# A change to a kernel

A Trainium2 kernel in raw Bass. Each change is traced through the code before it is run; then its result is given, and at the end why.

## The inputs

The reference program's inputs, by name, type and shape:

~~~text
x: float32 [2, 512, 128]
ctx_1024: float32 [2, 77, 128]
fside_BxSxS2_0: float32 [2, 512, 77]
mask_BxSxS2_ik1: int32 [2, 512, 77]
g_xattn: float32 [1]
g_ffn: float32 [1]
L0_xattn_wq_k: float32 [128, 128]
L0_xattn_wq_b: float32 [128]
L0_xattn_wk_k: float32 [128, 128]
L0_xattn_wk_b: float32 [128]
L0_xattn_wv_k: float32 [128, 128]
L0_xattn_wv_b: float32 [128]
L0_xattn_wo_k: float32 [128, 128]
L0_xattn_wo_b: float32 [128]
L0_ffn_ln_gamma: float32 [128]
L0_ffn_ln_beta: float32 [128]
L0_ffn_router_w: float32 [128, 8]
L0_ffn_gate_up_w: float32 [8, 128, 1024]
L0_ffn_down_w: float32 [8, 512, 128]
L0_ffn_shared_gate_up_w: float32 [128, 256]
L0_ffn_shared_down_w: float32 [128, 128]
~~~

## The kernel

This version passes the check below. Parts that the changes do not touch are left out, as marked.

~~~python
from contextlib import ExitStack
import concourse.bass as bass
from concourse import mybir
ALU = mybir.AluOpType
ACT = mybir.ActivationFunctionType
F32 = mybir.dt.float32
F32R = mybir.dt.float32r
BF16 = mybir.dt.bfloat16
I32 = mybir.dt.int32
U32 = mybir.dt.uint32
AX_X = mybir.AxisListType.X
def gated_block(nc, x, ctx_in, group_prob, mask, g_xattn, g_ffn, wq, bq, wk, bk, wv, bv, wo, bo,
                ln_gamma, ln_beta, router_w, gate_up_w, down_w, sh_gate_up_w, sh_down_w, out):
    P = 128
    B, S, D = x.shape
    S2 = ctx_in.shape[1]
    KP = S2 + S2 % 2
    H, DH = 16, D // 16
    G = 4
    HG = H // G
    TPB = S // P
    NT = B * TPB
    TOK = B * S
    E, F = down_w.shape[0], down_w.shape[1]
    FS = sh_down_w.shape[0]
    FC = F // P
    TOPK = 2
    PAIRS = TOPK * NT
    SLOT_TILES = TOK * TOPK // P + E - 1
    JC = SLOT_TILES + SLOT_TILES % 2
    EPS = 1e-5
    SP = 3 * P // G
    QSCALE = float(DH) ** -0.5
    assert D == P and FS == P and H == G * HG and HG * KP <= 512
    x_tiles = x.rearrange("b (t p) d -> p (b t) d", p=P)
    gp_tiles = group_prob.rearrange("b (t p) k -> p (b t) k", p=P)
    mask_tiles = mask.rearrange("b (t p) k -> p (b t) k", p=P)
    out_tiles = out.rearrange("b (t p) d -> p (b t) d", p=P)
    normed_dram = nc.dram_tensor("normed_rows", (TOK, D), F32, kind="Internal").ap()
    chosen_dram = nc.dram_tensor("chosen_rows", (TOPK * TOK + SLOT_TILES * P, D), F32, kind="Internal").ap()
    with ExitStack() as ctx:
        def sb(name, shape, dt=F32):
            return ctx.enter_context(nc.sbuf_tensor(name, shape, dt))
        attention = ExitStack()
        def at(name, shape, dt=F32):
            return attention.enter_context(nc.sbuf_tensor(name, shape, dt))
        def sem(name):
            return ctx.enter_context(nc.semaphore(name))
        quad = ctx.enter_context(nc.psum_tensor("banks0to3", [P, 4, 512], F32))
        bank = [quad[:, i, :] for i in range(4)] + \
            [ctx.enter_context(nc.psum_tensor(f"bank{i}", [P, 512], F32))[:] for i in range(4, 8)]
        x_sb = sb("x_sb", [P, NT, D])
        wo_sb = sb("wo_sb", [P, D])
        col_sb = sb("col_sb", [P, 2])
        gates_sb = sb("gates_sb", [P, 2])
# ... lines 56 to 60 left out
        ident = sb("ident", [P, P])
        ident_r = sb("ident_r", [P, P], F32R)
        earlier = sb("earlier", [P, P], BF16)
        ones = sb("ones", [P, P], BF16)
        upto = sb("upto", [P, E, E])
        iota_i = sb("iota_i", [P, P], I32)
# ... lines 67 to 71 left out
        neghalf = sb("neghalf", [P, NT])
        z_sb = sb("z_sb", [P, NT, D])
        zT = sb("zT", [P, TOK])
        tanh_g = sb("tanh_g", [P, 2])
        xb = sb("xb", [P, NT, D])
        x1 = sb("x1", [P, NT, D])
        ctx_sb = at("ctx_sb", [S2, B, D])
        gp_sb = at("gp_sb", [P, NT, S2])
        mask_sb = at("mask_sb", [P, NT, S2], I32)
        wq_sb, wk_sb, wv_sb = (at(n, [P, D]) for n in ("wq_sb", "wk_sb", "wv_sb"))
        wq3 = at("wq3", [P, G, 3, P // G])
        wk3 = at("wk3", [P, G, 3, P // G])
        bq_sb = at("bq_sb", [SP, G])
        bk_sb = at("bk_sb", [SP, G])
        bv_sb = at("bv_sb", [S2, D])
        bo_sb = at("bo_sb", [P, D])
        part_i = at("part_i", [SP, HG], I32)
        part_b = at("part_b", [SP, HG], I32)
        headsel = at("headsel", [SP, HG])
        stats = at("stats", [P, NT, 6])
        meanvar = at("meanvar", [P, NT, 2])
        veps = at("veps", [P, NT])
        rstd = at("rstd", [P, NT])
        q_stack = at("q_stack", [SP, G, TOK], F32R)
        ctxT = at("ctxT", [P, B, S2])
        k_full = at("k_full", [SP, G, B, S2])
        k_hi = at("k_hi", [SP, G, B, S2], F32R)
        k_stack = at("k_stack", [SP, G, B, HG, KP], F32R)
        v_pad = at("v_pad", [S2, B, G, HG, HG, DH])
        neg = at("neg", [P, NT, S2])
        neg_hi = at("neg_hi", [P, NT, KP], F32R)
        neg_lo = at("neg_lo", [P, NT, KP], F32R)
        bo_g = at("bo_g", [P, D])
# ... lines 105 to 177 left out
        chosen = sb("chosen", [P, TOPK, NT, D])
        sum1 = xb
        result = x_sb
        names = """x_in0 x_in1 ctx_in kv_in q_in col_in bias_in gp_in mask_in small_in sh_in gate_in
            w_in const iota_s headsel_s ident_s identr_s
            stats_s mv_s veps_s rstd_s z_s zT_ps zT_sb q_ps qhi_s qlo_s
            ctxT_ps ctxT_sb wq3_s wk3_s k_ps kf_s khi_s klo_s ks_s kz_s v_ps vz_s v_s neg_s negz_s neghi_s neglo_s tanh_s bog_s xb_s hotr_s
            score_s max_s shift_s exp_s prob_s pt_ps pt_sb o_ps r_ps r_sb sum_s rsum_s rwide_s
            att_s y_ps x1_s st2_s mv2_s ve2_s rs2_s ve3_s rs3_s rr_s z2_s z2_out x2_ps x2_s
            log_ps dstep gap_s egap_s member_s rank_ps cnt_ps vals_s list_ps list_s expert_s
# ... lines 188 to 193 left out
        def _(sp):
            sp.dma_start(x_sb[:, 0:TPB, :], x_tiles[:, 0:TPB, :]).then_inc(s["x_in0"], 16)
            sp.dma_start(wq_sb[:], wq).then_inc(s["q_in"], 16)
            sp.dma_start(x_sb[:, TPB:NT, :], x_tiles[:, TPB:NT, :]).then_inc(s["x_in1"], 16)
            sp.dma_start(gp_sb[:], gp_tiles).then_inc(s["gp_in"], 16)
            sp.dma_start(wo_sb[:], wo).then_inc(s["small_in"], 16)
            sp.dma_start(router_sb[:], router_w).then_inc(s["small_in"], 16)
            sp.dma_start(shgu_sb[:], sh_gate_up_w).then_inc(s["sh_in"], 16)
            sp.dma_start(shdown_sb[:], sh_down_w).then_inc(s["sh_in"], 16)
            for e in range(E):
                sp.dma_start(gu_sb[:, e * 2 * F:(e + 1) * 2 * F], gate_up_w[e]).then_inc(s["w_in"], 16)
                sp.dma_start(down_sb[:, e * FC * D:(e + 1) * FC * D].rearrange("p (c d) -> p c d", c=FC),
                             down_w[e].rearrange("(c p) d -> p c d", p=P)).then_inc(s["w_in"], 16)
            sp.wait_ge(s["z2_s"], NT)
            sp.dma_start(normed_dram.rearrange("(t p) d -> p t d", p=P), z2[:]).then_inc(s["z2_out"], 16)
            sp.wait_ge(s["scat_s"], 16 * SLOT_TILES)
            sp.dma_start(chosen[:], chosen_dram[0:TOPK * TOK, :].rearrange("(k t p) d -> p k t d", k=TOPK, p=P))\
                .then_inc(s["chosen_s"], 16)
            sp.wait_ge(s["result_s"], 1)
            sp.dma_start(out_tiles, result[:]).then_inc(s["out_s"], 16)
            sp.wait_ge(s["out_s"], 16)
        @block.gpsimd
        def _(pool):
            pool.memset(neghalf[:], -0.5).then_inc(s["const"], 1)
            pool.memset(ident[:], 0.0).then_inc(s["const"], 1)
            pool.wait_ge(s["const"], 2)
            pool.affine_select(out=ident[:], in_=ident[:], compare_op=ALU.not_equal, fill=1.0, base=0,
                               pattern=[[-1, P]], channel_multiplier=1).then_inc(s["ident_s"], 1)
            pool.iota(part_i[:], [[0, HG]], base=0, channel_multiplier=1).then_inc(s["iota_s"], 1)
            pool.iota(iota_i[:], [[1, P]], base=0, channel_multiplier=0).then_inc(s["iota_s"], 1)
            pool.wait_ge(s["veps_s"], 1)
            pool.tensor_tensor(rstd[:], veps[:], neghalf[:], ALU.pow).then_inc(s["rstd_s"], 1)
            pool.memset(v_pad[:], 0.0).then_inc(s["vz_s"], 1)
            pool.memset(k_stack[:, :, :, :, S2:KP].bitcast(F32), 0.0).then_inc(s["kz_s"], 1)
            pool.iota(row_i[:], [[TOK, TOPK], [P, NT]], base=0, channel_multiplier=1).then_inc(s["iota_s"], 1)
            pool.iota(dump_i[:], [[P, JC]], base=TOPK * TOK, channel_multiplier=1).then_inc(s["iota_s"], 1)
            pool.memset(ones[:], 1.0).then_inc(s["const"], 1)
            pool.memset(earlier[:], 1.0).then_inc(s["const"], 1)
# ... lines 232 to 234 left out
                               pattern=[[1, P]], channel_multiplier=-1).then_inc(s["const"], 1)
            pool.affine_select(out=upto[:], in_=upto[:], compare_op=ALU.is_ge, fill=0.0, base=0,
                               pattern=[[1, E], [-1, E]], channel_multiplier=0).then_inc(s["const"], 1)
            pool.wait_ge(s["bog_s"], 1)
            pool.wait_ge(s["x_in0"], 16)
            pool.wait_ge(s["x_in1"], 16)
            pool.tensor_tensor(xb[:], x_sb[:], bo_g[:].rearrange("p (a d) -> p a d", a=1).to_broadcast([P, NT, D]),
                               ALU.add).then_inc(s["xb_s"], 1)
            pool.wait_ge(s["gp_in"], 16)
            for t in range(NT):
                u = t % 2
# ... lines 246 to 262 left out
            def scatter(j):
                pool.wait_ge(s["yy_s"], j + 1)
                pool.indirect_dma_start(chosen_dram, bass.IndirectOffsetOnAxis(ap=sidx[:, j:j + 1], axis=0),
                                        y_all[:, j, :], None).then_inc(s["scat_s"], 16)
# ... lines 267 to 272 left out
        @block.scalar
        def _(act):
            act.dma_start(ctx_sb[:], ctx_in.rearrange("b k d -> k b d")).then_inc(s["ctx_in"], 16)
            act.dma_start(wk_sb[:], wk).then_inc(s["kv_in"], 16)
            act.dma_start(wv_sb[:], wv).then_inc(s["kv_in"], 16)
            act.dma_start(bv_sb[:], bv.rearrange("(a d) -> a d", a=1).to_broadcast([S2, D])).then_inc(s["kv_in"], 16)
            for dst, v in ((bk_sb, bk), (bq_sb, bq)):
                for a in range(3):
                    with nc.allow_non_contiguous_dma(reason="a bias on the partitions of its rows"):
                        act.dma_start(dst[32 * a:32 * a + 32, :], v.rearrange("(g r) -> r g", g=G))\
                            .then_inc(s["bias_in"], 16)
            act.dma_start(mask_sb[:], mask_tiles).then_inc(s["mask_in"], 16)
            act.dma_start(gates_sb[:, 0:1], g_xattn.rearrange("(a d) -> a d", a=1).to_broadcast([P, 1])).then_inc(s["gate_in"], 16)
            act.dma_start(gates_sb[:, 1:2], g_ffn.rearrange("(a d) -> a d", a=1).to_broadcast([P, 1])).then_inc(s["gate_in"], 16)
            for n, v in enumerate((ln_gamma, ln_beta)):
                act.dma_start(col_sb[:, n:n + 1], v.rearrange("(d a) -> d a", a=1)).then_inc(s["col_in"], 16)
            act.dma_start(bo_sb[:], bo.rearrange("(a d) -> a d", a=1).to_broadcast([P, D])).then_inc(s["gate_in"], 16)
            def evac(dst, src):
                return act.activation(dst, src, ACT.Copy)
            def thrice(dst, src):
                return act.activation(dst[:], src[:].rearrange("p (g a r) -> p g a r", g=G, a=1)
                                      .to_broadcast([P, G, 3, P // G]), ACT.Copy)
            act.wait_ge(s["kv_in"], 48)
            thrice(wk3, wk_sb).then_inc(s["wk3_s"], 1)
            act.wait_ge(s["ctxT_ps"], 1)
            evac(ctxT[:], bank[2][:, 0:B * S2].rearrange("p (b k) -> p b k", b=B)).then_inc(s["ctxT_sb"], 1)
            act.wait_ge(s["q_in"], 16)
            thrice(wq3, wq_sb).then_inc(s["wq3_s"], 1)
            for b in range(B):
                act.wait_ge(s["zT_ps"], b + 1)
                evac(zT[:, b * S:(b + 1) * S], bank[4 + b]).then_inc(s["zT_sb"], 1)
                if b == 0:
                    act.wait_ge(s["bias_in"], 96)
                for g in range(G):
                    act.wait_ge(s["q_ps"], b * G + g + 1)
                    act.activation(q_stack[:, g, b * S:(b + 1) * S], bank[g][0:SP, :], ACT.Identity,
                                   bias=bq_sb[:, g:g + 1]).then_inc(s["qhi_s"], 1)
            act.wait_ge(s["gate_in"], 48)
            act.activation(tanh_g[:], gates_sb[:], ACT.Tanh).then_inc(s["tanh_s"], 1)
            def exp_tile(t):
                u = t % 2
                act.wait_ge(s["shift_s"], t + 1)
                if t >= 2:
                    act.wait_ge(s["prob_s"], t - 1)
                    act.wait_ge(s["sum_s"], t - 1)
                act.activation(expd[:, u], shifted[:, u], ACT.Exp).then_inc(s["exp_s"], 1)
            def back_tile(t):
                u = t % 2
                for i in range(HG):
                    act.wait_ge(s["pt_ps"], HG * t + i + 1)
                    if i == 0 and t >= 2:
                        act.wait_ge(s["o_ps"], t - 1)
                    evac(probT[0:S2, u, i], bank[4 + i % 2][0:S2, :].rearrange("p (g q) -> p g q", g=G))\
                        .then_inc(s["pt_sb"], 1)
                act.wait_ge(s["r_ps"], t + 1)
                if t >= 2:
                    act.wait_ge(s["att_s"], t - 1)
                evac(rsumT[:, u], bank[6 + u][:, P:2 * P]).then_inc(s["r_sb"], 1)
            for t in range(NT + 2):
                if t >= 2:
                    back_tile(t - 2)
                if t < NT:
                    exp_tile(t)
            for b in range(B):
                act.wait_ge(s["x2_ps"], b + 1)
                act.activation(x2T[:, b * S:(b + 1) * S], bank[b], ACT.Identity, bias=col_sb[:, 1:2],
                               scale=col_sb[:, 0:1]).then_inc(s["x2_s"], 1)
            act.wait_ge(s["gap_s"], 1)
            act.activation(egap[:], gap[:], ACT.Exp).then_inc(s["egap_s"], 1)
# ... lines 342 to 345 left out
            def silu_tile(j, u):
                act.wait_ge(s["clip_s"], j + 1)
                act.activation(silu[:, u], gate[:, u], ACT.Silu).then_inc(s["silu_s"], 1)
            def hidT_tile(j, u):
                act.wait_ge(s["hT_ps"], j + 1)
                evac(hidT[:, u], bank[6]).then_inc(s["hT_s"], 1)
            def y_tile(j, u):
                act.wait_ge(s["yy_ps"], j + 1)
                act.activation(y_all[:, bass.ds(j, 1), :].rearrange("p a d -> p (a d)"), bank[7][:, 0:D],
                               ACT.Copy, scale=wslot[:, bass.ds(j, 1)]).then_inc(s["yy_s"], 1)
# ... lines 356 to 372 left out
        def _(pe):
            pe.wait_ge(s["ident_s"], 1)
            pe.wait_ge(s["ctx_in"], 16)
            for b in range(B):
                m = pe.transpose(bank[2][:, b * S2:(b + 1) * S2], ctx_sb[:, b, :], ident[0:S2, 0:S2])
            m.then_inc(s["ctxT_ps"], 1)
            pe.wait_ge(s["ctxT_sb"], 1)
            pe.wait_ge(s["kv_in"], 48)
            pe.wait_ge(s["wk3_s"], 1)
            for g in range(G):
                m = pe.matmul(bank[4 + g // 2][0:SP, (g % 2) * B * S2:(g % 2 + 1) * B * S2],
                              wk3[:, g].rearrange("p a r -> p (a r)"),
                              ctxT[:].rearrange("p b k -> p (b k)"), start=True, stop=True)
            m.then_inc(s["k_ps"], 1)
            for b in range(B):
                m = pe.matmul(bank[6 + b][0:S2, 0:D], ctxT[:, b, :], wv_sb[:], start=True, stop=True)
            m.then_inc(s["v_ps"], 1)
            pe.wait_ge(s["kf_s"], 1)
            for b in range(B):
                pe.wait_ge(s["z_s"], TPB * (b + 1))
                for t in range(TPB):
                    m = pe.transpose(bank[4 + b][:, t * P:(t + 1) * P], z_sb[:, b * TPB + t, :], ident[:])
                m.then_inc(s["zT_ps"], 1)
            pe.wait_ge(s["wq3_s"], 1)
            for b in range(B):
                pe.wait_ge(s["zT_sb"], b + 1)
                for g in range(G):
                    if b > 0:
                        pe.wait_ge(s["qlo_s"], (b - 1) * G + g + 1)
                        pe.wait_ge(s["qhi_s"], (b - 1) * G + g + 1)
                    pe.matmul(bank[g][0:SP, :],
                              wq3[:, g].rearrange("p a r -> p (a r)"),
                              zT[:, b * S:(b + 1) * S], start=True, stop=True).then_inc(s["q_ps"], 1)
            def scores(t):
                b = t // TPB
                if t == 0:
                    pe.wait_ge(s["identr_s"], 1)
                    pe.wait_ge(s["neglo_s"], 1)
                    pe.wait_ge(s["neghi_s"], 1)
                    pe.wait_ge(s["negz_s"], 2)
                    pe.wait_ge(s["ks_s"], G)
                    pe.wait_ge(s["kz_s"], 1)
                    pe.wait_ge(s["qlo_s"], B * G)
                    pe.wait_ge(s["qhi_s"], B * G)
                else:
                    pe.wait_ge(s["shift_s"], t)
                for g in range(G):
                    dst = bank[g][:, 0:HG * KP]
                    for n, part in enumerate((neg_hi, neg_lo)):
                        pe.matmul(dst, ident_r[:], part[:, t:t + 1, :].to_broadcast([P, HG, KP]),
                                  start=(n == 0), stop=False)
                    m = pe.matmul(dst, q_stack[:, g, t * P:(t + 1) * P],
                                  k_stack[:, g, b].rearrange("p i k -> p (i k)"), start=False, stop=True)
                m.then_inc(s["score_s"], 1)
            def attend(t):
                b, u = t // TPB, t % 2
                pe.wait_ge(s["prob_s"], t + 1)
                if t == 0:
                    pe.wait_ge(s["zT_sb"], B)
                    pe.wait_ge(s["v_s"], B * HG)
                def turn(i):
                    k = HG * t + i
                    if k >= 2:
                        pe.wait_ge(s["pt_sb"], k - 1)
                    for g in range(G):
                        m = pe.transpose(bank[4 + i % 2][0:S2, g * P:(g + 1) * P], prob[:, u, G * g + i, :], ident[:])
                    m.then_inc(s["pt_ps"], 1)
                def weigh(i):
                    pe.wait_ge(s["pt_sb"], HG * t + i + 1)
                    if i == 0 and t >= 2:
                        pe.wait_ge(s["x1_s"], t - 1)
                    for g in range(G):
                        m = pe.matmul(bank[6 + u][32 * g:32 * g + 32, 0:P],
                                      v_pad[:, b, g, i].rearrange("p a d -> p (a d)"), probT[0:S2, u, i, g, :],
                                      start=(i == 0), stop=(i == HG - 1))
                    return m
                turn(0)
                turn(1)
                for i in range(HG):
                    m = weigh(i)
                    if i + 2 < HG:
                        turn(i + 2)
                m.then_inc(s["o_ps"], 1)
                pe.wait_ge(s["rwide_s"], t + 1)
                pe.transpose(bank[6 + u][:, P:2 * P], rsum_wide[:, u].rearrange("p h d -> p (h d)"), ident[:])\
                    .then_inc(s["r_ps"], 1)
            def project(t):
                pe.wait_ge(s["att_s"], t + 1)
                if t == 0:
                    pe.wait_ge(s["small_in"], 32)
                pe.matmul(bank[6 + t % 2][:, 2 * P:2 * P + D], attT[:, t % 2], wo_sb[:], start=True, stop=True).then_inc(s["y_ps"], 1)
            for t in range(NT + 3):
                if t < NT:
                    scores(t)
                if 2 <= t < NT + 2:
                    attend(t - 2)
                if t >= 3:
                    project(t - 3)
            for b in range(B):
                pe.wait_ge(s["z2_s"], TPB * (b + 1))
                for t in range(TPB):
                    m = pe.transpose(bank[b][:, t * P:(t + 1) * P], z2[:, b * TPB + t, :], ident[:])
# ... lines 475 to 570 left out
        def _(dve):
            steps = [0]
            def step(ins):
                steps[0] += 1
                ins.then_inc(s["dstep"], 1)
                dve.wait_ge(s["dstep"], steps[0])
            def layer_stats(b, src, st, mv, name_st):
                for t in range(b * TPB, (b + 1) * TPB):
                    dve.bn_stats(st[:, t, :], src[:, t, :]).then_inc(s[name_st], 1)
                for t in range(b * TPB, (b + 1) * TPB):
                    dve.wait_ge(s[name_st], t + 1)
                    dve.bn_aggr(mv[:, t, :], st[:, t, :]).then_inc(s["mv_s"], 1)
            for b in range(B):
                dve.wait_ge(s[f"x_in{b}"], 16)
                layer_stats(b, x_sb, stats, meanvar, "stats_s")
            dve.wait_ge(s["mv_s"], NT)
            dve.tensor_scalar(veps[:], meanvar[:, :, 1], EPS, None, ALU.add).then_inc(s["veps_s"], 1)
            dve.memset(neg_hi[:, :, S2:KP].bitcast(F32), 0.0).then_inc(s["negz_s"], 1)
            dve.memset(neg_lo[:, :, S2:KP].bitcast(F32), 0.0).then_inc(s["negz_s"], 1)
            dve.wait_ge(s["mask_in"], 16)
            step(dve.tensor_scalar(neg[:], mask_sb[:], -1.0, 1e9, ALU.add, ALU.mult))
            dve.tensor_copy(neg_hi[:, :, 0:S2], neg[:]).then_inc(s["neghi_s"], 1)
            dve.wait_ge(s["neghi_s"], 1)
            dve.tensor_tensor(neg_lo[:, :, 0:S2], neg[:], neg_hi[:, :, 0:S2].bitcast(F32), ALU.subtract)\
                .then_inc(s["neglo_s"], 1)
            dve.wait_ge(s["ident_s"], 1)
            dve.tensor_copy(ident_r[:], ident[:]).then_inc(s["identr_s"], 1)
            dve.wait_ge(s["rstd_s"], 1)
            for t in range(NT):
                dve.tensor_scalar(z_sb[:, t, :], x_sb[:, t, :], meanvar[:, t, 0:1], rstd[:, t:t + 1],
                                  ALU.subtract, ALU.mult).then_inc(s["z_s"], 1)
            dve.wait_ge(s["iota_s"], 2)
            step(dve.tensor_scalar(part_b[:], part_i[:], 3, HG - 1, ALU.logical_shift_right, ALU.bitwise_and))
            step(dve.tensor_tensor(headsel[:], part_b[:], iota_i[0:SP, 0:HG], ALU.is_equal))
            dve.wait_ge(s["k_ps"], 1)
            dve.wait_ge(s["bias_in"], 96)
            for g in range(G):
                m = dve.tensor_scalar(k_full[:, g], bank[4 + g // 2][0:SP, (g % 2) * B * S2:(g % 2 + 1) * B * S2]
                                      .rearrange("p (b k) -> p b k", b=B), bk_sb[:, g:g + 1], QSCALE,
                                      ALU.add, ALU.mult)
            m.then_inc(s["kf_s"], 1)
            dve.wait_ge(s["kf_s"], 1)
            low = slice(2 * P // G, SP)
            dve.tensor_copy(k_hi[low], k_full[low]).then_inc(s["khi_s"], 1)
            dve.wait_ge(s["khi_s"], 1)
            dve.tensor_tensor(k_full[low], k_full[low], k_hi[low].bitcast(F32), ALU.subtract).then_inc(s["klo_s"], 1)
            dve.wait_ge(s["klo_s"], 1)
            for g in range(G):
                for b in range(B):
                    m = dve.tensor_tensor(k_stack[:, g, b, :, 0:S2],
                                          k_full[:, g, b:b + 1, :].to_broadcast([SP, HG, S2]),
                                          headsel[:].rearrange("p (i a) -> p i a", a=1).to_broadcast([SP, HG, S2]),
                                          ALU.mult)
                m.then_inc(s["ks_s"], 1)
            dve.wait_ge(s["v_ps"], 1)
            dve.wait_ge(s["kv_in"], 48)
            dve.wait_ge(s["vz_s"], 1)
            for b in range(B):
                for i in range(HG):
                    dve.tensor_tensor(
                        v_pad[:, b, :, i, i, :],
                        bank[6 + b][0:S2, 0:D].rearrange("p (g i d) -> p g i d", g=G, i=HG)[:, :, i, :],
                        bv_sb[:].rearrange("p (g i d) -> p g i d", g=G, i=HG)[:, :, i, :], ALU.add)\
                        .then_inc(s["v_s"], 1)
            mid = slice(P // G, 2 * P // G)
            for b in range(B):
                for g in range(G):
                    dve.wait_ge(s["qhi_s"], b * G + g + 1)
                    q_mid = q_stack[mid, g, b * S:(b + 1) * S]
                    dve.scalar_tensor_tensor(out=q_mid, in0=bank[g][mid, :], scalar=bq_sb[mid, g:g + 1],
                                             in1=q_mid.bitcast(F32), op0=ALU.add, op1=ALU.subtract)\
                        .then_inc(s["qlo_s"], 1)
            dve.wait_ge(s["tanh_s"], 1)
            dve.wait_ge(s["gate_in"], 48)
            dve.tensor_scalar(bo_g[:], bo_sb[:], tanh_g[:, 0:1], None, ALU.mult).then_inc(s["bog_s"], 1)
            def soft_sum(t):
                u = t % 2
                dve.wait_ge(s["exp_s"], t + 1)
                dve.tensor_reduce(sums[:, u, :], expd[:, u], AX_X, ALU.add).then_inc(s["sum_s"], 1)
                dve.wait_ge(s["sum_s"], t + 1)
                dve.reciprocal(rsum[:, u, :], sums[:, u, :]).then_inc(s["rsum_s"], 1)
                dve.wait_ge(s["rsum_s"], t + 1)
                if t >= 2:
                    dve.wait_ge(s["r_ps"], t - 1)
                dve.tensor_copy(rsum_wide[:, u], rsum[:, u, :].rearrange("p (h a) -> p h a", a=1)
                                .to_broadcast([P, H, DH])).then_inc(s["rwide_s"], 1)
# ... lines 657 to 668 left out
            def stats_2(t):
                dve.wait_ge(s["x1_s"], t + 1)
                dve.bn_stats(stats2[:, t, :], x1[:, t, :]).then_inc(s["st2_s"], 1)
            score_view = quad[:, :, 0:HG * KP].rearrange("p g (i k) -> p g i k", i=HG)[:, :, :, 0:S2]
            def by_group(ap):
                return ap.rearrange("p (g i) k -> p g i k", g=G)
            for t in range(NT + 4):
# ... lines 676 to 681 left out
                if t < NT:
# ... lines 683 to 689 left out
                    dve.tensor_tensor(by_group(shifted[:, u]), score_view,
                                      by_group(top[:, u, :].rearrange("p (h a) -> p h a", a=1).to_broadcast([P, H, S2])),
                                      ALU.subtract).then_inc(s["shift_s"], 1)
                if 1 <= t < NT + 1:
                    soft_sum(t - 1)
            stats_2(NT - 1)
            for t in range(NT):
                dve.wait_ge(s["st2_s"], t + 1)
                dve.bn_aggr(meanvar2[:, t, :], stats2[:, t, :]).then_inc(s["mv2_s"], 1)
            dve.wait_ge(s["mv2_s"], NT)
            dve.tensor_scalar(veps2[:], meanvar2[:, :, 1], EPS, None, ALU.add).then_inc(s["ve2_s"], 1)
            dve.wait_ge(s["rs2_s"], 1)
            step(dve.tensor_tensor(rr[:], rstd2[:], rstd2[:], ALU.mult))
# ... lines 703 to 800 left out
            def rows_copy(j, u):
                dve.wait_ge(s["xgT_ps"], j + 1)
                if not isinstance(j, int) or j > 1:
                    dve.wait_ge(s["gu_ps"], (j - 1) * 2)
                dve.tensor_scalar(xgT[:, u], bank[0][:, 0:P], col_sb[:, 0:1], col_sb[:, 1:2], ALU.mult, ALU.add)\
                    .then_inc(s["xgT_s"], 1)
            def clip_tile(j, u):
                dve.wait_ge(s["gu_ps"], j * 2 + 1)
                if not isinstance(j, int) or j > 1:
                    dve.wait_ge(s["silu_s"], j - 1)
                dve.tensor_scalar(gate[:, u], bank[2 + u], -10.0, 10.0, ALU.max, ALU.min).then_inc(s["clip_s"], 1)
            def hid_tile(j, u):
                dve.wait_ge(s["silu_s"], j + 1)
                dve.wait_ge(s["gu_ps"], j * 2 + 2)
                if not isinstance(j, int) or j > 1:
                    dve.wait_ge(s["hT_ps"], j - 1)
                dve.tensor_tensor(hid[:, u], bank[4 + u], silu[:, u], ALU.mult).then_inc(s["hid_s"], 1)
            rows_copy(0, 0)
            rows_copy(1, 1)
            clip_tile(0, 0)
            hid_tile(0, 0)
# ... lines 822 to 835 left out
_INS = ['x', 'ctx_1024', 'fside_BxSxS2_0', 'mask_BxSxS2_ik1', 'g_xattn', 'g_ffn', 'L0_xattn_wq_k', 'L0_xattn_wq_b',
# ... lines 837 to 839 left out
def kernel(**inputs):
# ... lines 841 to 846 left out
    for name in _INS:
        a = _np.ascontiguousarray(inputs[name])
        arrays[f"in_{name}_dram"] = a
        args.append(nc.dram_tensor(f"in_{name}_dram", a.shape, _mybir.dt.from_np(a.dtype), kind="ExternalInput").ap())
    shape = inputs["x"].shape
    args.append(nc.dram_tensor("out_0_dram", shape, _mybir.dt.float32, kind="ExternalOutput").ap())
# ... lines 853 to 856 left out
~~~

## The check

Each version is built for the chip and then run in the instruction-level simulator with its race detector on. The run must end, and the outputs must be finite and agree with the reference within bounds. A version can fail by a data race, a semaphore race, a deadlock, NaN or inf, wrong values, a read of memory that it has not written, or a refusal by the build. The simulator fills memory that was never written with NaN and refuses most reads of bytes that still belong to an earlier tile. The race detector takes semaphore waits and drains, with what follows from them, as order. Queue order serves between TensorE's matmuls and transposes, except in the row-tile case below; on another engine it does not order a compute instruction's write after an earlier compute instruction's read, whatever the distance. It also counts as data races, when nothing orders them, two engines on one PSUM bank and 32-partition quadrant, reads included; two matmuls from different row tiles of one tiling mode into one bank and quadrant; and two Pool instructions in which different Q7 cores both read or both write the same 16 partitions, the cores being counted from each operand's start partition. A wait on an engine's compute instruction covers its earlier compute instructions. Most reads of SBUF or PSUM bytes last written under another tensor's name are refused, padding included.

## Change 1, to the kernel above

~~~diff
--- before.py
+++ after.py
@@ -30,6 +30,7 @@
     JC = SLOT_TILES + SLOT_TILES % 2
     EPS = 1e-5
     SP = 3 * P // G
+    QU = 2 * P
     QSCALE = float(DH) ** -0.5
     assert D == P and FS == P and H == G * HG and HG * KP <= 512
     x_tiles = x.rearrange("b (t p) d -> p (b t) d", p=P)
@@ -83,6 +84,7 @@
         wk3 = at("wk3", [P, G, 3, P // G])
         bq_sb = at("bq_sb", [SP, G])
         bk_sb = at("bk_sb", [SP, G])
+        bkq = at("bkq", [SP, G])
         bv_sb = at("bv_sb", [S2, D])
         bo_sb = at("bo_sb", [P, D])
         part_i = at("part_i", [SP, HG], I32)
@@ -178,10 +180,10 @@
         chosen = sb("chosen", [P, TOPK, NT, D])
         sum1 = xb
         result = x_sb
-        names = """x_in0 x_in1 ctx_in kv_in q_in col_in bias_in gp_in mask_in small_in sh_in gate_in
+        names = """x_in0 x_in1 ctx_in k_in v_in q_in col_in bias_in gp_in mask_in0 mask_in1 small_in sh_in gate_in
             w_in const iota_s headsel_s ident_s identr_s
             stats_s mv_s veps_s rstd_s z_s zT_ps zT_sb q_ps qhi_s qlo_s
-            ctxT_ps ctxT_sb wq3_s wk3_s k_ps kf_s khi_s klo_s ks_s kz_s v_ps vz_s v_s neg_s negz_s neghi_s neglo_s tanh_s bog_s xb_s hotr_s
+            ctxT_ps ctxT_sb wq3_s wk3_s k_ps bkq_s kf_s khi_s klo_s ks_s0 ks_s1 kz_s v_ps vz_s v_s neg_s0 neg_s1 neg1_s negz_s tanh_s bog_s xb_s hotr_s
             score_s max_s shift_s exp_s prob_s pt_ps pt_sb o_ps r_ps r_sb sum_s rsum_s rwide_s
             att_s y_ps x1_s st2_s mv2_s ve2_s rs2_s ve3_s rs3_s rr_s z2_s z2_out x2_ps x2_s
             log_ps dstep gap_s egap_s member_s rank_ps cnt_ps vals_s list_ps list_s expert_s
@@ -195,9 +197,21 @@
             sp.dma_start(x_sb[:, 0:TPB, :], x_tiles[:, 0:TPB, :]).then_inc(s["x_in0"], 16)
             sp.dma_start(wq_sb[:], wq).then_inc(s["q_in"], 16)
             sp.dma_start(x_sb[:, TPB:NT, :], x_tiles[:, TPB:NT, :]).then_inc(s["x_in1"], 16)
+            for b in range(B):
+                sp.dma_start(mask_sb[:, b * TPB:(b + 1) * TPB, :], mask_tiles[:, b * TPB:(b + 1) * TPB, :])\
+                    .then_inc(s[f"mask_in{b}"], 16)
+            sp.dma_start(wv_sb[:], wv).then_inc(s["v_in"], 16)
+            sp.dma_start(bv_sb[:], bv.rearrange("(a d) -> a d", a=1).to_broadcast([S2, D])).then_inc(s["v_in"], 16)
+            sp.dma_start(gates_sb[:, 0:1], g_xattn.rearrange("(a d) -> a d", a=1).to_broadcast([P, 1]))\
+                .then_inc(s["gate_in"], 16)
+            sp.dma_start(gates_sb[:, 1:2], g_ffn.rearrange("(a d) -> a d", a=1).to_broadcast([P, 1]))\
+                .then_inc(s["gate_in"], 16)
+            sp.dma_start(bo_sb[:], bo.rearrange("(a d) -> a d", a=1).to_broadcast([P, D])).then_inc(s["gate_in"], 16)
             sp.dma_start(gp_sb[:], gp_tiles).then_inc(s["gp_in"], 16)
             sp.dma_start(wo_sb[:], wo).then_inc(s["small_in"], 16)
             sp.dma_start(router_sb[:], router_w).then_inc(s["small_in"], 16)
+            for n, v in enumerate((ln_gamma, ln_beta)):
+                sp.dma_start(col_sb[:, n:n + 1], v.rearrange("(d a) -> d a", a=1)).then_inc(s["col_in"], 16)
             sp.dma_start(shgu_sb[:], sh_gate_up_w).then_inc(s["sh_in"], 16)
             sp.dma_start(shdown_sb[:], sh_down_w).then_inc(s["sh_in"], 16)
             for e in range(E):
@@ -221,10 +235,14 @@
                                pattern=[[-1, P]], channel_multiplier=1).then_inc(s["ident_s"], 1)
             pool.iota(part_i[:], [[0, HG]], base=0, channel_multiplier=1).then_inc(s["iota_s"], 1)
             pool.iota(iota_i[:], [[1, P]], base=0, channel_multiplier=0).then_inc(s["iota_s"], 1)
-            pool.wait_ge(s["veps_s"], 1)
-            pool.tensor_tensor(rstd[:], veps[:], neghalf[:], ALU.pow).then_inc(s["rstd_s"], 1)
+            for b in range(B):
+                half = slice(b * TPB, (b + 1) * TPB)
+                pool.wait_ge(s["veps_s"], b + 1)
+                pool.tensor_tensor(rstd[:, half], veps[:, half], neghalf[:, half], ALU.pow).then_inc(s["rstd_s"], 1)
+            pool.wait_ge(s["ident_s"], 1)
+            pool.tensor_copy(ident_r[:], ident[:]).then_inc(s["identr_s"], 1)
+            pool.memset(k_stack[:, :, :, :, S2:KP].bitcast(F32), 0.0).then_inc(s["kz_s"], 1)
             pool.memset(v_pad[:], 0.0).then_inc(s["vz_s"], 1)
-            pool.memset(k_stack[:, :, :, :, S2:KP].bitcast(F32), 0.0).then_inc(s["kz_s"], 1)
             pool.iota(row_i[:], [[TOK, TOPK], [P, NT]], base=0, channel_multiplier=1).then_inc(s["iota_s"], 1)
             pool.iota(dump_i[:], [[P, JC]], base=TOPK * TOK, channel_multiplier=1).then_inc(s["iota_s"], 1)
             pool.memset(ones[:], 1.0).then_inc(s["const"], 1)
@@ -235,6 +253,21 @@
                                pattern=[[1, P]], channel_multiplier=-1).then_inc(s["const"], 1)
             pool.affine_select(out=upto[:], in_=upto[:], compare_op=ALU.is_ge, fill=0.0, base=0,
                                pattern=[[1, E], [-1, E]], channel_multiplier=0).then_inc(s["const"], 1)
+            second = slice(TPB, NT)
+            pool.wait_ge(s["mask_in1"], 16)
+            pool.tensor_scalar(neg[:, second], mask_sb[:, second], -1.0, 1e9, ALU.add, ALU.mult).then_inc(s["neg1_s"], 1)
+            pool.wait_ge(s["neg1_s"], 1)
+            pool.tensor_copy(neg_hi[:, second, 0:S2], neg[:, second]).then_inc(s["neg_s1"], 1)
+            pool.wait_ge(s["neg_s1"], 1)
+            pool.tensor_tensor(neg_lo[:, second, 0:S2], neg[:, second], neg_hi[:, second, 0:S2].bitcast(F32),
+                               ALU.subtract).then_inc(s["neg_s1"], 1)
+            pool.wait_ge(s["klo_s"], 1)
+            pool.wait_ge(s["kf_s"], G)
+            pool.wait_ge(s["headsel_s"], 1)
+            for g in range(G):
+                pool.tensor_tensor(k_stack[:, g, 1, :, 0:S2], k_full[:, g, 1:2, :].to_broadcast([SP, HG, S2]),
+                                   headsel[:].rearrange("p (i a) -> p i a", a=1).to_broadcast([SP, HG, S2]),
+                                   ALU.mult).then_inc(s["ks_s1"], 1)
             pool.wait_ge(s["bog_s"], 1)
             pool.wait_ge(s["x_in0"], 16)
             pool.wait_ge(s["x_in1"], 16)
@@ -273,40 +306,41 @@
         @block.scalar
         def _(act):
             act.dma_start(ctx_sb[:], ctx_in.rearrange("b k d -> k b d")).then_inc(s["ctx_in"], 16)
-            act.dma_start(wk_sb[:], wk).then_inc(s["kv_in"], 16)
-            act.dma_start(wv_sb[:], wv).then_inc(s["kv_in"], 16)
-            act.dma_start(bv_sb[:], bv.rearrange("(a d) -> a d", a=1).to_broadcast([S2, D])).then_inc(s["kv_in"], 16)
+            act.dma_start(wk_sb[:], wk).then_inc(s["k_in"], 16)
             for dst, v in ((bk_sb, bk), (bq_sb, bq)):
                 for a in range(3):
                     with nc.allow_non_contiguous_dma(reason="a bias on the partitions of its rows"):
                         act.dma_start(dst[32 * a:32 * a + 32, :], v.rearrange("(g r) -> r g", g=G))\
                             .then_inc(s["bias_in"], 16)
-            act.dma_start(mask_sb[:], mask_tiles).then_inc(s["mask_in"], 16)
-            act.dma_start(gates_sb[:, 0:1], g_xattn.rearrange("(a d) -> a d", a=1).to_broadcast([P, 1])).then_inc(s["gate_in"], 16)
-            act.dma_start(gates_sb[:, 1:2], g_ffn.rearrange("(a d) -> a d", a=1).to_broadcast([P, 1])).then_inc(s["gate_in"], 16)
-            for n, v in enumerate((ln_gamma, ln_beta)):
-                act.dma_start(col_sb[:, n:n + 1], v.rearrange("(d a) -> d a", a=1)).then_inc(s["col_in"], 16)
-            act.dma_start(bo_sb[:], bo.rearrange("(a d) -> a d", a=1).to_broadcast([P, D])).then_inc(s["gate_in"], 16)
             def evac(dst, src):
                 return act.activation(dst, src, ACT.Copy)
             def thrice(dst, src):
                 return act.activation(dst[:], src[:].rearrange("p (g a r) -> p g a r", g=G, a=1)
                                       .to_broadcast([P, G, 3, P // G]), ACT.Copy)
-            act.wait_ge(s["kv_in"], 48)
+            act.wait_ge(s["k_in"], 16)
             thrice(wk3, wk_sb).then_inc(s["wk3_s"], 1)
             act.wait_ge(s["ctxT_ps"], 1)
-            evac(ctxT[:], bank[2][:, 0:B * S2].rearrange("p (b k) -> p b k", b=B)).then_inc(s["ctxT_sb"], 1)
+            evac(ctxT[:], bank[7][:, 0:B * S2].rearrange("p (b k) -> p b k", b=B)).then_inc(s["ctxT_sb"], 1)
             act.wait_ge(s["q_in"], 16)
             thrice(wq3, wq_sb).then_inc(s["wq3_s"], 1)
-            for b in range(B):
-                act.wait_ge(s["zT_ps"], b + 1)
-                evac(zT[:, b * S:(b + 1) * S], bank[4 + b]).then_inc(s["zT_sb"], 1)
-                if b == 0:
-                    act.wait_ge(s["bias_in"], 96)
+            act.wait_ge(s["zT_ps"], 1)
+            evac(zT[:, 0:S], bank[0]).then_inc(s["zT_sb"], 1)
+            act.wait_ge(s["bkq_s"], 1)
+            act.wait_ge(s["k_ps"], 1)
+            for g in range(G):
+                act.activation(k_full[:, g], bank[2 + g // 2][0:SP, (g % 2) * B * S2:(g % 2 + 1) * B * S2]
+                               .rearrange("p (b k) -> p b k", b=B), ACT.Identity, bias=bkq[:, g:g + 1], scale=QSCALE)\
+                    .then_inc(s["kf_s"], 1)
+            act.wait_ge(s["zT_ps"], 2)
+            evac(zT[:, S:2 * S], bank[1]).then_inc(s["zT_sb"], 1)
+            def q_round(n):
                 for g in range(G):
-                    act.wait_ge(s["q_ps"], b * G + g + 1)
-                    act.activation(q_stack[:, g, b * S:(b + 1) * S], bank[g][0:SP, :], ACT.Identity,
-                                   bias=bq_sb[:, g:g + 1]).then_inc(s["qhi_s"], 1)
+                    act.wait_ge(s["q_ps"], n * G + g + 1)
+                    act.activation(q_stack[:, g, n * QU:(n + 1) * QU], bank[4 + g][0:SP, (n % 2) * QU:(n % 2 + 1) * QU],
+                                   ACT.Identity, bias=bq_sb[:, g:g + 1]).then_inc(s["qhi_s"], 1)
+            act.wait_ge(s["bias_in"], 96)
+            q_round(0)
+            q_round(1)
             act.wait_ge(s["gate_in"], 48)
             act.activation(tanh_g[:], gates_sb[:], ACT.Tanh).then_inc(s["tanh_s"], 1)
             def exp_tile(t):
@@ -333,6 +367,9 @@
                     back_tile(t - 2)
                 if t < NT:
                     exp_tile(t)
+                if t == 1:
+                    q_round(2)
+                    q_round(3)
             for b in range(B):
                 act.wait_ge(s["x2_ps"], b + 1)
                 act.activation(x2T[:, b * S:(b + 1) * S], bank[b], ACT.Identity, bias=col_sb[:, 1:2],
@@ -374,47 +411,60 @@
             pe.wait_ge(s["ident_s"], 1)
             pe.wait_ge(s["ctx_in"], 16)
             for b in range(B):
-                m = pe.transpose(bank[2][:, b * S2:(b + 1) * S2], ctx_sb[:, b, :], ident[0:S2, 0:S2])
+                m = pe.transpose(bank[7][:, b * S2:(b + 1) * S2], ctx_sb[:, b, :], ident[0:S2, 0:S2])
             m.then_inc(s["ctxT_ps"], 1)
+            def rows_transposed(b):
+                pe.wait_ge(s["z_s"], TPB * (b + 1))
+                for t in range(TPB):
+                    m = pe.transpose(bank[b][:, t * P:(t + 1) * P], z_sb[:, b * TPB + t, :], ident[:])
+                m.then_inc(s["zT_ps"], 1)
+            rows_transposed(0)
             pe.wait_ge(s["ctxT_sb"], 1)
-            pe.wait_ge(s["kv_in"], 48)
             pe.wait_ge(s["wk3_s"], 1)
             for g in range(G):
-                m = pe.matmul(bank[4 + g // 2][0:SP, (g % 2) * B * S2:(g % 2 + 1) * B * S2],
+                m = pe.matmul(bank[2 + g // 2][0:SP, (g % 2) * B * S2:(g % 2 + 1) * B * S2],
                               wk3[:, g].rearrange("p a r -> p (a r)"),
                               ctxT[:].rearrange("p b k -> p (b k)"), start=True, stop=True)
             m.then_inc(s["k_ps"], 1)
-            for b in range(B):
-                m = pe.matmul(bank[6 + b][0:S2, 0:D], ctxT[:, b, :], wv_sb[:], start=True, stop=True)
-            m.then_inc(s["v_ps"], 1)
-            pe.wait_ge(s["kf_s"], 1)
-            for b in range(B):
-                pe.wait_ge(s["z_s"], TPB * (b + 1))
-                for t in range(TPB):
-                    m = pe.transpose(bank[4 + b][:, t * P:(t + 1) * P], z_sb[:, b * TPB + t, :], ident[:])
-                m.then_inc(s["zT_ps"], 1)
-            pe.wait_ge(s["wq3_s"], 1)
-            for b in range(B):
-                pe.wait_ge(s["zT_sb"], b + 1)
+            def queries(n):
+                if n == 0:
+                    pe.wait_ge(s["wq3_s"], 1)
                 for g in range(G):
-                    if b > 0:
-                        pe.wait_ge(s["qlo_s"], (b - 1) * G + g + 1)
-                        pe.wait_ge(s["qhi_s"], (b - 1) * G + g + 1)
-                    pe.matmul(bank[g][0:SP, :],
+                    if n >= 2:
+                        pe.wait_ge(s["qlo_s"], (n - 2) * G + g + 1)
+                        pe.wait_ge(s["qhi_s"], (n - 2) * G + g + 1)
+                    if g == 0:
+                        if n == 2:
+                            pe.wait_ge(s["v_s"], B * HG)
+                        pe.wait_ge(s["zT_sb"], n * QU // S + 1)
+                    pe.matmul(bank[4 + g][0:SP, (n % 2) * QU:(n % 2 + 1) * QU],
                               wq3[:, g].rearrange("p a r -> p (a r)"),
-                              zT[:, b * S:(b + 1) * S], start=True, stop=True).then_inc(s["q_ps"], 1)
+                              zT[:, n * QU:(n + 1) * QU], start=True, stop=True).then_inc(s["q_ps"], 1)
+            def values():
+                pe.wait_ge(s["v_in"], 32)
+                pe.wait_ge(s["qlo_s"], 1)
+                pe.wait_ge(s["qhi_s"], 1)
+                for b in range(B):
+                    m = pe.matmul(bank[4][0:S2, b * D:(b + 1) * D], ctxT[:, b, :], wv_sb[:], start=True, stop=True)
+                m.then_inc(s["v_ps"], 1)
+            queries(0)
+            rows_transposed(1)
+            queries(1)
             def scores(t):
                 b = t // TPB
                 if t == 0:
                     pe.wait_ge(s["identr_s"], 1)
-                    pe.wait_ge(s["neglo_s"], 1)
-                    pe.wait_ge(s["neghi_s"], 1)
                     pe.wait_ge(s["negz_s"], 2)
-                    pe.wait_ge(s["ks_s"], G)
                     pe.wait_ge(s["kz_s"], 1)
-                    pe.wait_ge(s["qlo_s"], B * G)
-                    pe.wait_ge(s["qhi_s"], B * G)
-                else:
+                    pe.wait_ge(s["kf_s"], G)
+                    pe.wait_ge(s["zT_sb"], B)
+                if t % TPB == 0:
+                    pe.wait_ge(s[f"neg_s{b}"], 2)
+                    pe.wait_ge(s[f"ks_s{b}"], G)
+                if t * P % QU == 0:
+                    pe.wait_ge(s["qlo_s"], (t * P // QU + 1) * G)
+                    pe.wait_ge(s["qhi_s"], (t * P // QU + 1) * G)
+                if t > 0:
                     pe.wait_ge(s["shift_s"], t)
                 for g in range(G):
                     dst = bank[g][:, 0:HG * KP]
@@ -428,8 +478,9 @@
                 b, u = t // TPB, t % 2
                 pe.wait_ge(s["prob_s"], t + 1)
                 if t == 0:
-                    pe.wait_ge(s["zT_sb"], B)
                     pe.wait_ge(s["v_s"], B * HG)
+                    pe.wait_ge(s["qlo_s"], TOK // QU * G)
+                    pe.wait_ge(s["qhi_s"], TOK // QU * G)
                 def turn(i):
                     k = HG * t + i
                     if k >= 2:
@@ -464,6 +515,11 @@
             for t in range(NT + 3):
                 if t < NT:
                     scores(t)
+                if t == 0:
+                    values()
+                if t == 1:
+                    queries(2)
+                    queries(3)
                 if 2 <= t < NT + 2:
                     attend(t - 2)
                 if t >= 3:
@@ -574,75 +630,71 @@
                 steps[0] += 1
                 ins.then_inc(s["dstep"], 1)
                 dve.wait_ge(s["dstep"], steps[0])
-            def layer_stats(b, src, st, mv, name_st):
+            def layer_stats(b):
+                dve.wait_ge(s[f"x_in{b}"], 16)
+                tiles = range(b * TPB, (b + 1) * TPB)
+                for t in tiles:
+                    dve.bn_stats(stats[:, t, :], x_sb[:, t, :]).then_inc(s["stats_s"], 1)
+                for t in tiles:
+                    dve.wait_ge(s["stats_s"], t + 1)
+                    dve.bn_aggr(meanvar[:, t, :], stats[:, t, :]).then_inc(s["mv_s"], 1)
+                dve.wait_ge(s["mv_s"], TPB * (b + 1))
+                half = slice(b * TPB, (b + 1) * TPB)
+                dve.tensor_scalar(veps[:, half], meanvar[:, half, 1], EPS, None, ALU.add).then_inc(s["veps_s"], 1)
+            def normalised(b):
+                dve.wait_ge(s["rstd_s"], b + 1)
                 for t in range(b * TPB, (b + 1) * TPB):
-                    dve.bn_stats(st[:, t, :], src[:, t, :]).then_inc(s[name_st], 1)
-                for t in range(b * TPB, (b + 1) * TPB):
-                    dve.wait_ge(s[name_st], t + 1)
-                    dve.bn_aggr(mv[:, t, :], st[:, t, :]).then_inc(s["mv_s"], 1)
-            for b in range(B):
-                dve.wait_ge(s[f"x_in{b}"], 16)
-                layer_stats(b, x_sb, stats, meanvar, "stats_s")
-            dve.wait_ge(s["mv_s"], NT)
-            dve.tensor_scalar(veps[:], meanvar[:, :, 1], EPS, None, ALU.add).then_inc(s["veps_s"], 1)
+                    dve.tensor_scalar(z_sb[:, t, :], x_sb[:, t, :], meanvar[:, t, 0:1], rstd[:, t:t + 1],
+                                      ALU.subtract, ALU.mult).then_inc(s["z_s"], 1)
+            layer_stats(0)
+            layer_stats(1)
             dve.memset(neg_hi[:, :, S2:KP].bitcast(F32), 0.0).then_inc(s["negz_s"], 1)
             dve.memset(neg_lo[:, :, S2:KP].bitcast(F32), 0.0).then_inc(s["negz_s"], 1)
-            dve.wait_ge(s["mask_in"], 16)
-            step(dve.tensor_scalar(neg[:], mask_sb[:], -1.0, 1e9, ALU.add, ALU.mult))
-            dve.tensor_copy(neg_hi[:, :, 0:S2], neg[:]).then_inc(s["neghi_s"], 1)
-            dve.wait_ge(s["neghi_s"], 1)
-            dve.tensor_tensor(neg_lo[:, :, 0:S2], neg[:], neg_hi[:, :, 0:S2].bitcast(F32), ALU.subtract)\
-                .then_inc(s["neglo_s"], 1)
-            dve.wait_ge(s["ident_s"], 1)
-            dve.tensor_copy(ident_r[:], ident[:]).then_inc(s["identr_s"], 1)
-            dve.wait_ge(s["rstd_s"], 1)
-            for t in range(NT):
-                dve.tensor_scalar(z_sb[:, t, :], x_sb[:, t, :], meanvar[:, t, 0:1], rstd[:, t:t + 1],
-                                  ALU.subtract, ALU.mult).then_inc(s["z_s"], 1)
             dve.wait_ge(s["iota_s"], 2)
             step(dve.tensor_scalar(part_b[:], part_i[:], 3, HG - 1, ALU.logical_shift_right, ALU.bitwise_and))
-            step(dve.tensor_tensor(headsel[:], part_b[:], iota_i[0:SP, 0:HG], ALU.is_equal))
-            dve.wait_ge(s["k_ps"], 1)
+            dve.tensor_tensor(headsel[:], part_b[:], iota_i[0:SP, 0:HG], ALU.is_equal).then_inc(s["headsel_s"], 1)
+            normalised(0)
             dve.wait_ge(s["bias_in"], 96)
-            for g in range(G):
-                m = dve.tensor_scalar(k_full[:, g], bank[4 + g // 2][0:SP, (g % 2) * B * S2:(g % 2 + 1) * B * S2]
-                                      .rearrange("p (b k) -> p b k", b=B), bk_sb[:, g:g + 1], QSCALE,
-                                      ALU.add, ALU.mult)
-            m.then_inc(s["kf_s"], 1)
-            dve.wait_ge(s["kf_s"], 1)
+            dve.tensor_scalar(bkq[:], bk_sb[:], QSCALE, None, ALU.mult).then_inc(s["bkq_s"], 1)
+            dve.wait_ge(s["mask_in0"], 16)
+            first = slice(0, TPB)
+            step(dve.tensor_scalar(neg[:, first], mask_sb[:, first], -1.0, 1e9, ALU.add, ALU.mult))
+            dve.tensor_copy(neg_hi[:, first, 0:S2], neg[:, first]).then_inc(s["neg_s0"], 1)
+            dve.wait_ge(s["neg_s0"], 1)
+            dve.tensor_tensor(neg_lo[:, first, 0:S2], neg[:, first], neg_hi[:, first, 0:S2].bitcast(F32), ALU.subtract)\
+                .then_inc(s["neg_s0"], 1)
+            dve.wait_ge(s["kf_s"], G)
             low = slice(2 * P // G, SP)
             dve.tensor_copy(k_hi[low], k_full[low]).then_inc(s["khi_s"], 1)
             dve.wait_ge(s["khi_s"], 1)
             dve.tensor_tensor(k_full[low], k_full[low], k_hi[low].bitcast(F32), ALU.subtract).then_inc(s["klo_s"], 1)
             dve.wait_ge(s["klo_s"], 1)
+            dve.wait_ge(s["headsel_s"], 1)
             for g in range(G):
+                dve.tensor_tensor(k_stack[:, g, 0, :, 0:S2], k_full[:, g, 0:1, :].to_broadcast([SP, HG, S2]),
+                                  headsel[:].rearrange("p (i a) -> p i a", a=1).to_broadcast([SP, HG, S2]),
+                                  ALU.mult).then_inc(s["ks_s0"], 1)
+            normalised(1)
+            def q_low(n):
+                mid = slice(P // G, 2 * P // G)
+                for g in range(G):
+                    dve.wait_ge(s["qhi_s"], n * G + g + 1)
+                    q_mid = q_stack[mid, g, n * QU:(n + 1) * QU]
+                    dve.scalar_tensor_tensor(out=q_mid, in0=bank[4 + g][mid, (n % 2) * QU:(n % 2 + 1) * QU],
+                                             scalar=bq_sb[mid, g:g + 1], in1=q_mid.bitcast(F32), op0=ALU.add,
+                                             op1=ALU.subtract).then_inc(s["qlo_s"], 1)
+            def values_padded():
+                dve.wait_ge(s["v_ps"], 1)
+                dve.wait_ge(s["v_in"], 32)
+                dve.wait_ge(s["vz_s"], 1)
                 for b in range(B):
-                    m = dve.tensor_tensor(k_stack[:, g, b, :, 0:S2],
-                                          k_full[:, g, b:b + 1, :].to_broadcast([SP, HG, S2]),
-                                          headsel[:].rearrange("p (i a) -> p i a", a=1).to_broadcast([SP, HG, S2]),
-                                          ALU.mult)
-                m.then_inc(s["ks_s"], 1)
-            dve.wait_ge(s["v_ps"], 1)
-            dve.wait_ge(s["kv_in"], 48)
-            dve.wait_ge(s["vz_s"], 1)
-            for b in range(B):
-                for i in range(HG):
-                    dve.tensor_tensor(
-                        v_pad[:, b, :, i, i, :],
-                        bank[6 + b][0:S2, 0:D].rearrange("p (g i d) -> p g i d", g=G, i=HG)[:, :, i, :],
-                        bv_sb[:].rearrange("p (g i d) -> p g i d", g=G, i=HG)[:, :, i, :], ALU.add)\
-                        .then_inc(s["v_s"], 1)
-            mid = slice(P // G, 2 * P // G)
-            for b in range(B):
-                for g in range(G):
-                    dve.wait_ge(s["qhi_s"], b * G + g + 1)
-                    q_mid = q_stack[mid, g, b * S:(b + 1) * S]
-                    dve.scalar_tensor_tensor(out=q_mid, in0=bank[g][mid, :], scalar=bq_sb[mid, g:g + 1],
-                                             in1=q_mid.bitcast(F32), op0=ALU.add, op1=ALU.subtract)\
-                        .then_inc(s["qlo_s"], 1)
-            dve.wait_ge(s["tanh_s"], 1)
-            dve.wait_ge(s["gate_in"], 48)
-            dve.tensor_scalar(bo_g[:], bo_sb[:], tanh_g[:, 0:1], None, ALU.mult).then_inc(s["bog_s"], 1)
+                    for i in range(HG):
+                        dve.tensor_tensor(
+                            v_pad[:, b, :, i, i, :],
+                            bank[4][0:S2, b * D:(b + 1) * D].rearrange("p (g i d) -> p g i d", g=G, i=HG)[:, :, i, :],
+                            bv_sb[:].rearrange("p (g i d) -> p g i d", g=G, i=HG)[:, :, i, :], ALU.add)\
+                            .then_inc(s["v_s"], 1)
+            q_low(0)
             def soft_sum(t):
                 u = t % 2
                 dve.wait_ge(s["exp_s"], t + 1)
@@ -690,6 +742,15 @@
                     dve.tensor_tensor(by_group(shifted[:, u]), score_view,
                                       by_group(top[:, u, :].rearrange("p (h a) -> p h a", a=1).to_broadcast([P, H, S2])),
                                       ALU.subtract).then_inc(s["shift_s"], 1)
+                if t == 0:
+                    q_low(1)
+                    values_padded()
+                    dve.wait_ge(s["tanh_s"], 1)
+                    dve.wait_ge(s["gate_in"], 48)
+                    dve.tensor_scalar(bo_g[:], bo_sb[:], tanh_g[:, 0:1], None, ALU.mult).then_inc(s["bog_s"], 1)
+                if t == 1:
+                    q_low(2)
+                    q_low(3)
                 if 1 <= t < NT + 1:
                     soft_sum(t - 1)
             stats_2(NT - 1)
~~~

### Trace

1. The diff, hunk by hunk.
- Adds `QU = 2 * P` = 256 and the buffer `bkq` [96, 4].
- Semaphore names: `kv_in` splits into `k_in`/`v_in`, `mask_in` into `mask_in0/1`, and `ks_s` into `ks_s0/1`. `neg_s0/1`, `neg1_s` and `bkq_s` appear; `neghi_s`/`neglo_s` go.
- SP queue: gains the mask halves, wv, bv, gates, bo and the two LN columns. The ACT queue loses them.
- Pool: rstd per half, `ident_r`, kz before vz, the second half of neg, and `k_stack` for b = 1.
- ACT: ctxT read from bank 7, zT from banks 0/1, `k_full` from banks 2/3, and queries through `q_round(n)` on half banks of 4..7. Rounds 2 and 3 come after `exp_tile(1)`.
- PE: matching banks. `queries(n)` writes columns `(n % 2) * QU` of bank 4+g, and `values()` writes bank 4. The waits in scores and attend are regrouped.
- DVE: per-batch stats, `normalised(b)`, `bkq`, first half of neg, `k_stack` for b = 0, `q_low(n)`, `values_padded`, and `bo_g` inside t == 0.
Shapes: zT batch b fills a 512-column bank, so S = 512, TPB = 4, NT = 8, TOK = 1024 and n runs 0..3.

2. Are the moved loads awaited? ACT waits `k_in` 16 for one wk load. PE waits `v_in` 32 before wv is read, and DVE waits `v_in` 32 before bv. Both neg halves wait on their own mask semaphore. `gate_in` still totals 48 on ACT and on DVE, and `bias_in` still totals 96. Each count is the full sum of its DMAs, so these loads are covered.

3. The early chain. `layer_stats(0)` gives `veps_s` 1, Pool gives `rstd_s` 1, and `normalised(0)` takes `z_s` to 4. PE, after the ctxT transposes, passes `z_s` >= 4 and writes bank 0. ACT evacuates bank 7, then bank 0 after `zT_ps` 1. Only then does ACT wait for `bkq_s` and `k_ps`. Could DVE hold `bkq_s` back? It needs only `normalised(0)` and the biases, and neither waits for ACT's k work. PE's k matmuls wait for `ctxT_sb` and `wk3_s`, both earlier on ACT. No cycle.

4. The k path. ACT computes QSCALE*k + bkq with bkq = bk*QSCALE, the same formula expanded. DVE waits `kf_s` >= 4, writes `k_hi`, then `k_full[low]`, raising `klo_s`. Pool waits `klo_s`, `kf_s` 4 and `headsel_s` before it reads batch 1, while DVE reads batch 0. The `k_stack` writes are disjoint, and the padding comes from `kz_s`, which scores(0) awaits. Pool touches only SBUF here, so the PSUM ban does not apply.

5. neg on Pool: `neg1_s` covers neg, `neg_s1` 1 covers `neg_hi`, and `neg_s1` 2 covers `neg_lo`. All operands start at partition 0, so core k works on the same 16 partitions in each. scores(4) waits `neg_s1` >= 2 and `ks_s1` >= 4. `ident_r` is awaited through `identr_s`. These reads have writers and waits.

6. Bank reuse ahead of scores. scores(0) writes banks 0..3 after `zT_sb` >= 2 (ACT done with banks 0 and 1) and `kf_s` >= 4 (ACT done with banks 2 and 3). queries(0) writes bank 7 behind `ctxT_sb`. No overlap arises there.

7. Loop progress. PE order: queries(0), rows_transposed(1), queries(1), scores(0), values, scores(1), queries(2), queries(3). DVE after `q_low(0)`: the t = 0 shift, `q_low(1)`, `values_padded`, `bo_g`. PE's scores(1) needs `shift_s` 1, which comes before DVE's wait for `v_ps`, and values precedes scores(1). queries(2) needs `qlo_s` 1.. and `v_s` 8, produced in DVE's t = 0. ACT's `q_round(2)` follows `exp_tile(1)`, which needs `shift_s` 2, and PE's scores(1) precedes queries(2). DVE's `q_low(2)` follows that shift. `tanh_s` comes after `q_round(1)`, whose `q_ps` 8 precedes scores(0). The printed waits form no cycle; lines 683 to 689 are not visible.

8. Query halves: who keeps PE off a bank that ACT reads? n = 0 puts g = 0 in bank 4, partitions 0..95, columns 0..255. n = 1 puts g = 0 in bank 4, the same partitions, columns 256..511. Addresses are disjoint, but bank and quadrants 0, 1 and 2 are the same. In `queries` the waits on `qlo_s`/`qhi_s` stand under `if n >= 2:`, so n = 1 has only `pe.wait_ge(s["zT_sb"], n * QU // S + 1)`. That value is 256 // 512 + 1 = 1.

9. The zT_sb value of 1 was already met in queries(0). After queries(0), PE does `rows_transposed(1)`, waiting `z_s` >= 8, and then writes bank 4 for n = 1. On ACT, `q_round(0)` g = 0 reads bank 4 once `q_ps` >= 1, after evacuating bank 1 behind `zT_ps` 2. `zT_ps` 2 is PE's last increment before queries(1), so ACT's read comes after it and PE's matmul comes after it. Does either wait for the other? PE's n = 1 matmul for g = 0 awaits no `qhi_s`, and ACT's g = 0 read awaits only `q_ps` 1, not 5. They are unordered. The Trainium skill's PSUM page says a collision goes by bank and quadrant, whatever the columns, and is not arbitrated.

10. The same gap elsewhere. DVE's `q_low(0)` reads bank 4 partitions 32..63 after `qhi_s` 1, while ACT's `q_round(1)` g = 0 reads bank 4 after `q_ps` 5, with no wait on `qlo_s`. PE's n = 1 writes are not ordered with that DVE read either. `values()` asks for `qlo_s` 1 and `qhi_s` 1, and scores(0) has asked for 4. Neither covers `q_round(1)` g = 0, which raises `qhi_s` to 5, so PE may write bank 4 quadrants while ACT reads them.

11. Would the overlap alter values first? `start=True` for n = 1 clears written-bits but leaves data, and each query matmul is a complete group, so columns 0..255 stay intact. The fault is one of access order, not of accumulation.

12. Weighing. Loads, neg, k and the printed wait graph hold. The missing order between `queries(1)` and `q_round(0)` on banks 4..7 exists on every schedule, because no wait connects them, and it arises before any score is computed. The later pairs of step 10 reinforce it. The forecast is a data race of the PSUM-bank kind.

Verdict before the run: it fails with a data race (chance of passing: 4 in 100).

### Result

The version failed with a data race.

~~~text
PsumBankConflict: PSUM bank conflict (core 0): Activation READ(bank4) and the earlier PE WRITE(bank4) both use PSUM bank 4, partitions 0-31, and nothing orders them: the earlier instruction is PE instruction #19 and engine Activation is only synchronized with PE instructions through #18.
Prior Instruction I-636 :  PE Matmult wait:S[zT_sb]>=1 out=[dt.float32@bank4_set+256:[[512, 96], [1, 256]]] in=[dt.float32@zT_set+256:[[1024, 128], [1, 256]], dt.float32@wq3_set:[[384, 128], [1, 96]]] start_tensor_calc=True stop_tensor_calc=True tile_size=(128, 128) tile_position=(0, 0)  update:S[q_ps]++1
Current Instruction I-374 : ACT Activation wait:S[q_ps]>=1 out=[dt.float32r@q_stack_set:[[4096, 96], [1, 256]]] in=[dt.float32@bank4_set:[[512, 96], [1, 256]], dt.float32@bq_sb_set:[[4, 96], [1, 1]], 1, 0] func=ActivationFunctionType.Identity  update:S[qhi_s]++1
~~~

## Trying a fix

Steps 8 to 10 found it. PE instruction #19, writing `bank4_set+256`, is `queries(1)` g = 0; the ACT read behind `q_ps>=1` is `q_round(0)`. A repair needs each query round to await the previous round's reads, and `values()` to await round 1's.

~~~diff
--- before.py
+++ after.py
@@ -431,7 +431,7 @@
                     pe.wait_ge(s["wq3_s"], 1)
                 for g in range(G):
-                    if n >= 2:
-                        pe.wait_ge(s["qlo_s"], (n - 2) * G + g + 1)
-                        pe.wait_ge(s["qhi_s"], (n - 2) * G + g + 1)
+                    if n >= 1:
+                        pe.wait_ge(s["qlo_s"], (n - 1) * G + g + 1)
+                        pe.wait_ge(s["qhi_s"], (n - 1) * G + g + 1)
                     if g == 0:
                         if n == 2:
@@ -443,6 +443,6 @@
             def values():
                 pe.wait_ge(s["v_in"], 32)
-                pe.wait_ge(s["qlo_s"], 1)
-                pe.wait_ge(s["qhi_s"], 1)
+                pe.wait_ge(s["qlo_s"], G + 1)
+                pe.wait_ge(s["qhi_s"], G + 1)
                 for b in range(B):
                     m = pe.matmul(bank[4][0:S2, b * D:(b + 1) * D], ctxT[:, b, :], wv_sb[:], start=True, stop=True)
~~~

Each round's write to bank 4+g now follows both reads of the round before, and through `q_ps` so does ACT's next read. The new risk is deadlock: `q_low(0)` precedes the loop, `q_low(1)` precedes `values_padded()`, and `q_low(2)` needs only `queries(2)` and `exp_tile(1)`, so the printed waits close no cycle. A second fault on a moved bank or buffer, or in left-out lines, remains possible. Chance of passing: 86 in 100.

The patched version failed with a data race.

~~~text
RaceCondition: Single-core race (core 0)
READ(col_sb) without proper synchronization with prior op WRITE(col_sb) that updates col_in to 32, but this READ only waited on col_in >= 0. The prior op is SDMA packets on HWDGE queue of SP (qSPDynamicHW) engines 0,1,2,3,4,5,6,7,8,9,10,11,12,13,14,15 (#14 on engine 0).
Prior Instruction I-66 :  SP DMACopy out=[dt.float32@col_sb_set+1:[[2, 128], [1, 1]]] in=[dt.float32@in_L0_ffn_ln_beta_dram_set:[[1, 128], [1, 1]]] queue=qSPDynamicHW mode=Copy oob_is_err=True cce_op=AluOpType.bypass single_packet=False ant_dge_precooked=True  update:S[col_in]+=16
Current Instruction I-528 : ACT Activation wait:S[x2_ps]>=1 out=[dt.float32@zT_set:[[1024, 128], [1, 512]]] in=[dt.float32@banks0to3_set:[[2048, 128], [1, 512]], dt.float32@col_sb_set+1:[[2, 128], [1, 1]], dt.float32@col_sb_set:[[2, 128], [1, 1]], 0] func=ActivationFunctionType.Identity  update:S[x2_s]++1
~~~

### A second try, on top of the first

The PSUM conflict is gone; a fault it hid now shows. ACT's activation I-528, behind `x2_ps` 1, reads both columns of `col_sb` as scale and bias, yet has waited only for `col_in` 0. Before change 1 the ACT queue issued the `col_sb` loads before `bo_sb`, so the wait for `gate_in` 48 likely covered them through each engine's strongly ordered increments. The change moved them to the SP queue behind `bo_sb`, and `gate_in` now says nothing of them. Two loads add 16 each, so this repair supplies `col_in` 32 ahead of the ACT read. `rows_copy` on DVE reads `col_sb` too, and no printed DVE line waits for `col_in`; a wait before `rr` covers it. Waits at the readers hold whatever the queue order.

~~~diff
--- before.py
+++ after.py
@@ -372,4 +372,6 @@
                     q_round(3)
             for b in range(B):
+                if b == 0:
+                    act.wait_ge(s["col_in"], 32)
                 act.wait_ge(s["x2_ps"], b + 1)
                 act.activation(x2T[:, b * S:(b + 1) * S], bank[b], ACT.Identity, bias=col_sb[:, 1:2],
@@ -761,4 +763,5 @@
             dve.tensor_scalar(veps2[:], meanvar2[:, :, 1], EPS, None, ALU.add).then_inc(s["ve2_s"], 1)
             dve.wait_ge(s["rs2_s"], 1)
+            dve.wait_ge(s["col_in"], 32)
             step(dve.tensor_tensor(rr[:], rstd2[:], rstd2[:], ALU.mult))
             step(dve.tensor_tensor(rr[:], rr[:], meanvar2[:, :, 1], ALU.mult))
~~~

`col_in` reaches 32 only when both column loads have landed, so the ACT read is ordered after them, and the DVE wait covers the later `rows_copy` reads. SP issues these loads without waiting for any engine, so neither wait can deadlock. The remaining risk is another load or buffer whose order came through the old ACT queue, or a later fault in left-out lines; the attention part already ran clean. Chance of passing: 85 in 100.

The patched version passed the check.

The pass confirms both faults gone and the waits free of deadlock. The patch cures them and keeps the column halves; on each of banks 4 to 7 the `queries(1)` write now follows the round 0 reads of ACT and DVE of that same bank. The DVE wait for `col_in` was not tested alone and is not proven needed. In the first forecast "needs only `queries(2)` and `exp_tile(1)`" is false: on DVE `q_low(2)` also follows `values_padded()` and `bo_g`. The patched version was not run on a chip.

## Why change 1 failed

The rule that decides the first fault comes from the check: two engines on one PSUM bank and 32-partition quadrant must be ordered, whatever the columns. The original kernel had this protection in its `if b > 0:` waits.

The second fault falls under the rule for loads: an engine that reads what a DMA wrote must be ordered after that DMA's completion, here by a wait that covers it, and a move to another queue can take away a cover that came from issue order.

A chip would be harmed whenever the two bank accesses overlap: the Trainium skill's page on PSUM reports collisions for a TensorE write against a ScalarE read even at disjoint columns, with error 1004 and wrong data read. This kernel on a chip: not run.

The trace in hindsight. The forecast was right for the version as changed. Steps 8 and 9 decided it. Step 2 asks whether the moved loads are awaited and is right for the loads it names, but it passes over the two `col_sb` loads: they moved too, and the second message shows that ACT read them with no wait for `col_in`. Step 12's finding that "Loads" hold is false for them. Step 3 is false in "It needs only `normalised(0)` and the biases": DVE also passes the `x_in1` wait of `layer_stats(1)` and `iota_s` >= 2 first; neither depends on ACT's k work, so its no-cycle finding stands. Step 7's "produced in DVE's t = 0" is false for `qlo_s` 1..4, which `q_low(0)` raises before the loop; `v_s` 8 is from t = 0. Step 10's further pairs were not reported by a message; the patched version orders them through `if n >= 1:` and `G + 1`. Step 7 left lines 683 to 689 open, and the passing run shows no deadlock through them.

To carry over. When a change splits a PSUM bank into column halves for successive rounds, check that each access is ordered, directly or through other waits, with the other engines' accesses to the other half in the same quadrants, reads included, since a conflict goes by bank and quadrant and not by column. When it moves a load to another queue, check that each reader still has a wait that covers it, directly or through what another wait implies.
